# A change to a kernel

A Trainium2 kernel in Tile for eight cores. Each change is traced through the code before it is run; then its result is given, and at the end why.

## The inputs

From the reference program:

~~~python
kernel_name = 'mk_seq_preln_d1_jaxref_r8_a76617'
~~~

The reference program's inputs, by name, type and shape, before any split over the cores:

~~~text
L0_attn_x: bfloat16 [8, 512, 128]
L0_attn_Wq: bfloat16 [128, 128]
L0_attn_bq: bfloat16 [128]
L0_attn_Wk: bfloat16 [128, 128]
L0_attn_bk: bfloat16 [128]
L0_attn_Wv: bfloat16 [128, 128]
L0_attn_bv: bfloat16 [128]
L0_attn_Wo: bfloat16 [128, 128]
L0_attn_bo: bfloat16 [128]
L0_attn_head_mask: bfloat16 [16]
L0_ffn_Wfc_s: bfloat16 [128, 512]
L0_ffn_bfc_s: bfloat16 [512]
L0_ffn_Wproj_s: bfloat16 [512, 128]
L0_ffn_bproj_s: bfloat16 [128]
L0_ffn_Wr: bfloat16 [128, 8]
L0_ffn_Wfc: bfloat16 [8, 128, 512]
L0_ffn_bfc: bfloat16 [8, 512]
L0_ffn_Wproj: bfloat16 [8, 512, 128]
L0_ffn_bproj: bfloat16 [8, 128]
~~~

## The kernel

This version passes the check below.

~~~python
import concourse.bass as bass
import concourse.tile as tile
from concourse import mybir
import numpy as np
import ml_dtypes
from concourse.masks import make_identity
_N_CORES = 8
F32 = mybir.dt.float32
BF16 = mybir.dt.bfloat16
I32 = mybir.dt.int32
U32 = mybir.dt.uint32
ALU = mybir.AluOpType
ACT = mybir.ActivationFunctionType
PSUM = bass.MemoryType.PSUM
H, D, C = 16, 8, 128
T = 512
NT = 4
E = 8
NE = E + 1
HID = 512
EPS = 1e-5
SCALE = 1.0 / (8.0 ** 0.5)
SHIFT = 64.0 / SCALE
(O_ID, O_INDK, O_INDQ, O_BLK, O_PERM, O_GM, O_KM, O_QC, O_KC) = (
    0, 128, 256, 768, 896, 1024, 1028, 1032, 1033)
N_CONST = 1034
def _constants():
    p = np.arange(128)
    a = np.zeros((128, N_CONST), np.float32)
    a[p, O_ID + p] = 1.0
    h, d = p // 8, p % 8
    g, j = h // 4, h % 4
    a[p, O_INDK + 32 * j + g] = 1.0
    a[p, O_INDQ + 128 * g + 32 * j + 8] = -0.5
    r = p % 32
    a[p[r < 4], O_BLK + (p - r + 8)[r < 4]] = 1.0
    a[p, O_PERM + 32 * j + d] = 1.0
    for k in range(4):
        a[g == k, O_GM + k] = 1.0
        a[r == k, O_KM + k] = -0.5
    a[r == 8, O_QC] = SHIFT
    a[r == 8, O_KC] = 1.0
    return a.astype(ml_dtypes.bfloat16)
def input_shard_spec():
    return {"L0_attn_x": (("core_a", "core_b", "hbm"), None, None)}
def kernel(tc, ins, outs):
    nc = tc.nc
    out = outs[0][:, :, :]
    ins = {k: v[tuple(slice(None) for _ in v.shape)] for k, v in ins.items()}
    x = ins["L0_attn_x"]
    Wfc, Wproj = ins["L0_ffn_Wfc"], ins["L0_ffn_Wproj"]
    consts_t = nc.inline_tensor(_constants(), name="consts_t")
    consts = consts_t[:, :]
    with (
        tc.tile_pool(name="const", bufs=1) as cst,
        tc.tile_pool(name="work", bufs=1) as wk,
        tc.tile_pool(name="ptile", bufs=6) as pp,
        tc.tile_pool(name="htile", bufs=4) as hp,
        tc.tile_pool(name="small", bufs=2) as sm,
        tc.tile_pool(name="psS", bufs=3, space=PSUM) as psS,
        tc.tile_pool(name="psA", bufs=2, space=PSUM) as psA,
    ):
        x_sb = cst.tile([128, NT, C], BF16, name="x_sb")
        nc.sync.dma_start(out=x_sb[:], in_=x[0].rearrange("(p n) c -> p n c", n=NT))
        cb = cst.tile([128, N_CONST], BF16, name="cb")
        nc.scalar.dma_start(out=cb[:], in_=consts)
        wnat = cst.tile([128, 4, C], BF16, name="wnat")
        for i, nm in enumerate(("Wq", "Wk", "Wv", "Wo")):
            eng = nc.scalar if i < 2 else nc.sync
            eng.dma_start(out=wnat[:, i, :], in_=ins["L0_attn_" + nm][:, :])
        bqk = cst.tile([128, 2], BF16, name="bqk")
        nc.gpsimd.dma_start(out=bqk[:, 0:1], in_=ins["L0_attn_bq"].rearrange("(p o) -> p o", o=1))
        nc.gpsimd.dma_start(out=bqk[:, 1:2], in_=ins["L0_attn_bk"].rearrange("(p o) -> p o", o=1))
        bv_b = cst.tile([128, C], BF16, name="bv_b")
        nc.sync.dma_start(out=bv_b[:], in_=ins["L0_attn_bv"].partition_broadcast(128))
        bo_b = cst.tile([128, C], BF16, name="bo_b")
        nc.sync.dma_start(out=bo_b[:], in_=ins["L0_attn_bo"].partition_broadcast(128))
        hm = cst.tile([128, H], BF16, name="hm")
        nc.sync.dma_start(out=hm[:], in_=ins["L0_attn_head_mask"].partition_broadcast(128))
        wfc = cst.tile([128, NE, HID], BF16, name="wfc")
        w0b = cst.tile([128, NE, HID], BF16, name="w0b")
        wpj = cst.tile([128, NE, 4, C], BF16, name="wpj")
        wr = cst.tile([128, E], BF16, name="wr")
        wr0 = cst.tile([128, E], BF16, name="wr0")
        bpj = cst.tile([NE, C], BF16, name="bpj")
        nc.sync.dma_start(out=wfc[:, 0, :], in_=ins["L0_ffn_Wfc_s"][:, :])
        nc.sync.dma_start(out=wfc[:, 1:NE, :], in_=Wfc.rearrange("e c h -> c e h"))
        nc.sync.dma_start(out=w0b[:, 0, :], in_=ins["L0_ffn_Wfc_s"][0, :].partition_broadcast(128))
        nc.sync.dma_start(out=w0b[:, 1:NE, :], in_=Wfc[:, 0, :].partition_broadcast(128))
        nc.sync.dma_start(out=wr[:], in_=ins["L0_ffn_Wr"][:, :])
        nc.sync.dma_start(out=wr0[:], in_=ins["L0_ffn_Wr"][0, :].partition_broadcast(128))
        nc.sync.dma_start(out=bpj[0:E, :], in_=ins["L0_ffn_bproj"][:, :])
        nc.sync.dma_start(out=bpj[E:NE, :], in_=ins["L0_ffn_bproj_s"].rearrange("(o c) -> o c", o=1))
        nc.sync.dma_start(
            out=wpj[:, 0, :, :], in_=ins["L0_ffn_Wproj_s"].rearrange("(p j) c -> p j c", j=4)
        )
        nc.sync.dma_start(
            out=wpj[:, 1:NE, :, :], in_=Wproj.rearrange("e (p j) c -> p e j c", j=4)
        )
        ident = cb[:, O_ID : O_ID + 128]
        pidx = cst.tile([128, 1], I32, name="pidx")
        nc.gpsimd.iota(pidx[:], [[0, 1]], base=0, channel_multiplier=1)
        eio = cst.tile([128, E], F32, name="eio")
        nc.gpsimd.iota(eio[:], [[1, E]], base=0, channel_multiplier=0, allow_small_or_imprecise_dtypes=True)
        v_aug = cst.tile([128, NT, H, 10], BF16, name="v_aug")
        nc.gpsimd.memset(v_aug[:, :, :, 8:10], 1.0)
        cfq = cst.tile([128, 2], F32, name="cfq")
        nc.vector.tensor_copy(cfq[:], cb[:, O_QC : O_QC + 2])
        wpad = cst.tile([128, 2, H, 32], BF16, name="wpad")
        nc.gpsimd.memset(wpad[:], 0.0)
        bqkf = cst.tile([128, 2], F32, name="bqkf")
        nc.vector.tensor_copy(bqkf[:], bqk[:])
        bmask = cst.tile([128, 2, 4], BF16, name="bmask")
        for i in range(2):
            nc.vector.tensor_scalar(
                bmask[:, i, :], cb[:, O_GM : O_GM + 4], bqkf[:, i : i + 1], None, ALU.mult
            )
        wT = cst.tile([128, 4, C], BF16, name="wT")
        pw = psA.tile([128, 4, C], BF16, name="pw", tag="aux")
        for i in range(4):
            nc.tensor.transpose(pw[:, i, :], wnat[:, i, :], ident)
        nc.vector.tensor_copy(wT[:], pw[:])
        nc.vector.tensor_copy(
            wpad[:, :, :, 0:8], wT[:, 0:2, :].rearrange("c w (h d) -> c w h d", d=D)
        )
        xh = wk.tile([128, NT, C], BF16, name="xh")
        st = sm.tile([128, NT, 6], F32, name="st")
        mv = sm.tile([128, NT, 2], F32, name="mv")
        for n in range(NT):
            nc.vector.bn_stats(st[:, n, :], x_sb[:, n, :])
            nc.vector.bn_aggr(mv[:, n, :], st[:, n, :])
        epsc = cst.tile([128, 1], F32, name="epsc")
        nc.vector.memset(epsc[:], EPS)
        lnv = sm.tile([128, NT], F32, name="lnv")
        rstd = sm.tile([128, NT], F32, name="rstd")
        nc.scalar.activation(lnv[:], mv[:, :, 1], ACT.Ln, bias=epsc[:], scale=1.0)
        nc.scalar.activation(rstd[:], lnv[:], ACT.Exp, scale=-0.5)
        for n in range(NT):
            nc.vector.tensor_scalar(
                xh[:, n, :], x_sb[:, n, :], mv[:, n, 0:1], rstd[:, n : n + 1], ALU.subtract, ALU.mult
            )
        px = psA.tile([128, NT, C], BF16, name="px", tag="aux")
        for n in range(NT):
            nc.tensor.transpose(px[:, n, :], xh[:, n, :], ident)
        xT = wk.tile([128, T], BF16, name="xT")
        nc.vector.tensor_copy(xT[:], px[:].rearrange("p n c -> p (n c)"))
        qk = psS.tile([128, 2, T], F32, name="qk", tag="S")
        nc.tensor.matmul(qk[:, 1, :], lhsT=wT[:, 1, :], rhs=xT[:], start=True, stop=True)
        nc.tensor.matmul(qk[:, 0, :], lhsT=wT[:, 0, :], rhs=xT[:], start=True, stop=True)
        sq = wk.tile([128, 2, T], BF16, name="sq")
        nc.scalar.activation(sq[:, 1, :], qk[:, 1, :], ACT.Square, bias=bqkf[:, 1:2], scale=1.0)
        nc.scalar.activation(sq[:, 0, :], qk[:, 0, :], ACT.Square, bias=bqkf[:, 0:1], scale=1.0)
        kn = psS.tile([128, T], F32, name="kn", tag="S")
        nc.tensor.matmul(kn[:], lhsT=cb[:, O_INDK : O_INDK + 128], rhs=sq[:, 1, :], start=True, stop=True)
        pb0 = psA.tile([128, 2, 4], F32, name="pb0", tag="aux")
        perm = cb[:, O_PERM : O_PERM + 128]
        nc.tensor.matmul(pb0[:], lhsT=perm, rhs=bmask[:], start=True, stop=True)
        bias0 = wk.tile([128, 2, 4], F32, name="bias0")
        nc.vector.tensor_scalar(bias0[:, 0, :], pb0[:, 0, :], cfq[:, 0:1], None, ALU.add)
        nc.vector.tensor_scalar(bias0[:, 1, :], pb0[:, 1, :], cfq[:, 1:2], None, ALU.add)
        km = sm.tile([128, 1], F32, name="km")
        nc.vector.tensor_reduce(km[:], kn[:], mybir.AxisListType.X, ALU.max)
        kmm = sm.tile([128, 4], BF16, name="kmm")
        nc.vector.tensor_scalar(kmm[:], cb[:, O_KM : O_KM + 4], km[:], None, ALU.mult)
        pb1 = psA.tile([128, 4], F32, name="pb1", tag="aux")
        nc.tensor.matmul(pb1[:], lhsT=cb[:, O_BLK : O_BLK + 128], rhs=kmm[:], start=True, stop=True)
        biasq = wk.tile([128, 4], F32, name="biasq")
        nc.vector.tensor_tensor(biasq[:], pb1[:], bias0[:, 0, :], ALU.add)
        qT = wk.tile([128, 4, T], BF16, name="qT")
        kT = wk.tile([128, 4, T], BF16, name="kT")
        def qkgroup(g):
            pool, tag = (psS, "S") if g == 0 else (psA, "aux")
            pk = pool.tile([128, T], F32, name="pk", tag=tag)
            lw = wpad[:, 1, 4 * g : 4 * g + 4, :].rearrange("c h d -> c (h d)")
            nc.tensor.matmul(pk[:], lhsT=lw, rhs=xT[:], start=True, stop=True)
            if g == 0:
                nc.scalar.activation(kT[:, g, :], pk[:], ACT.Identity, bias=bias0[:, 1, g : g + 1], scale=1.0)
            else:
                nc.vector.tensor_scalar(kT[:, g, :], pk[:], bias0[:, 1, g : g + 1], None, ALU.add)
            pq = pool.tile([128, T], F32, name="pq", tag=tag)
            lw = wpad[:, 0, 4 * g : 4 * g + 4, :].rearrange("c h d -> c (h d)")
            nc.tensor.matmul(pq[:], lhsT=lw, rhs=xT[:], start=True, stop=False)
            nc.tensor.matmul(
                pq[:], lhsT=cb[:, O_INDQ + 128 * g : O_INDQ + 128 * (g + 1)], rhs=sq[:, 0, :],
                start=False, stop=True,
            )
            nc.vector.tensor_scalar(qT[:, g, :], pq[:], biasq[:, g : g + 1], None, ALU.add)
        qkgroup(0)
        pv = psS.tile([128, NT, C], F32, name="pv", tag="S")
        for n in range(NT):
            nc.tensor.matmul(
                pv[:, n, :], lhsT=xT[:, n * 128 : (n + 1) * 128], rhs=wT[:, 2, :], start=True, stop=True
            )
        for n in range(NT):
            nc.vector.tensor_tensor(
                v_aug[:, n, :, 0:8],
                pv[:, n, :].rearrange("p (h d) -> p h d", d=D),
                bv_b[:].rearrange("p (h d) -> p h d", d=D),
                ALU.add,
            )
        for g in range(1, 4):
            qkgroup(g)
        xb = wk.tile([128, NT, C], F32, name="xb")
        for n in range(NT):
            nc.gpsimd.tensor_tensor(xb[:, n, :], x_sb[:, n, :], bo_b[:], ALU.add)
        nc.vector.tensor_tensor(wfc[:], wfc[:], w0b[:], ALU.subtract)
        nc.vector.tensor_tensor(wr[:], wr[:], wr0[:], ALU.subtract)
        nc.sync.dma_start(out=wfc[0:1, 0, :], in_=ins["L0_ffn_bfc_s"].rearrange("(o h) -> o h", o=1))
        nc.sync.dma_start(out=wfc[0:1, 1:NE, :], in_=ins["L0_ffn_bfc"].rearrange("(o e) h -> o e h", o=1))
        mine = [wk.tile([128, 2, C], BF16, name=f"mine{hf}") for hf in range(2)]
        every = [wk.tile([128, 8, 2 * C], BF16, name=f"every{hf}") for hf in range(2)]
        state = [dict() for _ in range(2)]
        def attention(hf):
            q0 = hf * 256
            o = psA.tile([128, 2, H, 9], F32, name=f"o{hf}", tag="aux")
            first = True
            for m in range(4):
                for jp in range(2):
                    for kp in range(2):
                        s = psS.tile([128, 4, 256], F32, name="s", tag="S")
                        for b in range(2):
                            j = 2 * jp + b
                            for k2 in range(2):
                                kt = 2 * kp + k2
                                nc.tensor.matmul(
                                    s[:, 2 * b + k2, :],
                                    lhsT=kT[32 * j : 32 * j + 32, m, kt * 128 : (kt + 1) * 128],
                                    rhs=qT[32 * j : 32 * j + 32, m, q0 : q0 + 256],
                                    start=True,
                                    stop=True,
                                )
                        p = pp.tile([128, 4, 256], BF16, name="p", tag="p")
                        nc.scalar.activation(p[:], s[:], ACT.Exp, scale=SCALE)
                        for b in range(2):
                            h = 4 * m + 2 * jp + b
                            for k2 in range(2):
                                kt = 2 * kp + k2
                                for qt in range(2):
                                    last = m == 3 and jp == 1 and kp == 1 and b == 1 and k2 == 1 and qt == 1
                                    nc.tensor.matmul(
                                        o[:, qt, h, :],
                                        lhsT=p[:, 2 * b + k2, qt * 128 : (qt + 1) * 128],
                                        rhs=v_aug[:, kt, h, 0:9],
                                        start=first,
                                        stop=last,
                                        skip_group_check=True,
                                    )
                                    first = False
            state[hf]["o"] = o
        def post(hf):
            o = state[hf]["o"]
            rz = sm.tile([128, 2, H], F32, name="rz")
            nc.vector.reciprocal(rz[:], o[:, :, :, 8])
            on = sm.tile([128, 2, H, D], BF16, name="on")
            for qt in range(2):
                nc.vector.tensor_tensor(
                    on[:, qt],
                    o[:, qt, :, 0:8],
                    rz[:, qt, :].unsqueeze(2).to_broadcast([128, H, D]),
                    ALU.mult,
                )
            po = psA.tile([128, 2, C], BF16, name="po", tag="aux")
            for qt in range(2):
                nc.tensor.transpose(po[:, qt, :], on[:, qt].rearrange("p h d -> p (h d)"), ident)
            oT = sm.tile([128, 2, C], BF16, name="oT")
            nc.vector.tensor_copy(oT[:], po[:])
            pa = psA.tile([128, 2, C], F32, name="pa", tag="aux")
            for qt in range(2):
                nc.tensor.matmul(pa[:, qt, :], lhsT=oT[:, qt, :], rhs=woT[:], start=True, stop=True)
            acc = wk.tile([128, 2, C], F32, name=f"acc{hf}")
            nc.vector.tensor_tensor(acc[:], pa[:], xb[:, 2 * hf : 2 * hf + 2, :], ALU.add)
            st2 = sm.tile([128, 2, 6], F32, name="st2")
            mv2 = sm.tile([128, 2, 2], F32, name="mv2")
            for qt in range(2):
                nc.vector.bn_stats(st2[:, qt, :], acc[:, qt, :])
                nc.vector.bn_aggr(mv2[:, qt, :], st2[:, qt, :])
            ve = sm.tile([128, 2], F32, name="ve")
            nc.vector.tensor_scalar(ve[:], mv2[:, :, 1], EPS, None, ALU.add)
            vh = sm.tile([128, 2], F32, name="vh")
            nc.vector.tensor_scalar(vh[:], ve[:], -0.5, None, ALU.mult)
            y = sm.tile([128, 2], F32, name="y")
            nc.vector.tensor_scalar(
                y[:].bitcast(I32), ve[:].bitcast(I32), -0.5, float(0x5F3759DF), ALU.mult, ALU.add
            )
            t = sm.tile([128, 2], F32, name="t")
            for _ in range(3):
                nc.vector.tensor_tensor(t[:], y[:], y[:], ALU.mult)
                nc.vector.tensor_tensor(t[:], t[:], vh[:], ALU.mult)
                nc.vector.scalar_tensor_tensor(y[:], t[:], 1.5, y[:], ALU.add, ALU.mult)
            x2 = sm.tile([128, 2, C], BF16, name="x2")
            for qt in range(2):
                nc.vector.tensor_scalar(
                    x2[:, qt, :], acc[:, qt, :], mv2[:, qt, 0:1], y[:, qt : qt + 1], ALU.subtract, ALU.mult
                )
            nc.vector.memset(x2[:, :, 0:1], 1.0)
            p2 = psA.tile([128, 2, C], BF16, name="p2", tag="aux")
            for qt in range(2):
                nc.tensor.transpose(p2[:, qt, :], x2[:, qt, :], ident)
            x2T = wk.tile([128, 256], BF16, name=f"x2T{hf}")
            nc.vector.tensor_copy(x2T[:], p2[:].rearrange("p a c -> p (a c)"))
            state[hf].update(acc=acc, x2T=x2T)
        def router(hf):
            x2T = state[hf]["x2T"]
            pl = psA.tile([128, 2, E], F32, name="pl", tag="aux")
            for qt in range(2):
                nc.tensor.matmul(
                    pl[:, qt, :], lhsT=x2T[:, qt * 128 : (qt + 1) * 128], rhs=wr[:], start=True, stop=True
                )
            lg = sm.tile([128, 2, E], F32, name="lg")
            nc.vector.tensor_copy(lg[:], pl[:])
            mx = sm.tile([128, 2, 8], F32, name="mx")
            ix = sm.tile([128, 2, 8], U32, name="ix")
            for qt in range(2):
                nc.vector.max(mx[:, qt, :], lg[:, qt, :])
                nc.vector.max_index(ix[:, qt, :], mx[:, qt, :], lg[:, qt, :])
            ixf = sm.tile([128, 2, 2], F32, name="ixf")
            nc.vector.tensor_copy(ixf[:], ix[:, :, 0:2])
            df = sm.tile([128, 2], F32, name="df")
            nc.vector.tensor_tensor(df[:], mx[:, :, 0], mx[:, :, 1], ALU.subtract)
            th = sm.tile([128, 2], F32, name="th")
            nc.scalar.activation(th[:], df[:], ACT.Tanh, scale=0.5)
            w12 = sm.tile([128, 2, 2], F32, name="w12")
            nc.vector.tensor_scalar(w12[:, 0, :], th[:], 0.5, 0.5, ALU.mult, ALU.add)
            nc.vector.tensor_scalar(w12[:, 1, :], th[:], -0.5, 0.5, ALU.mult, ALU.add)
            ga = sm.tile([128, 2, E], F32, name="ga")
            gb = sm.tile([128, 2, E], F32, name="gb")
            for qt in range(2):
                nc.vector.tensor_scalar(
                    ga[:, qt, :], eio[:], ixf[:, qt, 0:1], w12[:, 0, qt : qt + 1], ALU.is_equal, ALU.mult
                )
                nc.vector.tensor_scalar(
                    gb[:, qt, :], eio[:], ixf[:, qt, 1:2], w12[:, 1, qt : qt + 1], ALU.is_equal, ALU.mult
                )
            gate = wk.tile([128, 2, E], F32, name=f"gate{hf}")
            nc.vector.tensor_tensor(gate[:], ga[:], gb[:], ALU.add)
            gbf = sm.tile([128, 2, NE], BF16, name="gbf")
            nc.vector.memset(gbf[:], 1.0)
            nc.vector.tensor_copy(gbf[:, :, 0:E], gate[:])
            pg = psA.tile([NE, 2, C], BF16, name="pg", tag="aux")
            for qt in range(2):
                nc.tensor.transpose(pg[:, qt, :], gbf[:, qt, :], ident)
            gT = wk.tile([NE, 2, C], BF16, name=f"gT{hf}")
            nc.vector.tensor_copy(gT[:], pg[:])
            state[hf].update(gate=gate, gT=gT)
        def fc(hf, e):
            x2T = state[hf]["x2T"]
            f = psS.tile([128, 4, 256], F32, name="f", tag="S")
            wv = wfc[:, e, :].rearrange("c (p j) -> c j p", j=4)
            for j in range(4):
                nc.tensor.matmul(f[:, j, :], lhsT=wv[:, j, :], rhs=x2T[:], start=True, stop=True)
            h = hp.tile([128, 4, 256], BF16, name="h", tag="h")
            nc.scalar.activation(h[:], f[:], ACT.Gelu_apprx_tanh)
            return h
        def proj(hf, e, h):
            pr = psA.tile([128, 2, C], F32, name="pr", tag="aux")
            for qt in range(2):
                for j in range(4):
                    nc.tensor.matmul(
                        pr[:, qt, :],
                        lhsT=h[:, j, qt * 128 : (qt + 1) * 128],
                        rhs=wpj[:, e, j, :],
                        start=(j == 0),
                        stop=(j == 3),
                    )
            acc, gate = state[hf]["acc"], state[hf].get("gate")
            if e == 0:
                nc.vector.tensor_tensor(acc[:], pr[:], acc[:], ALU.add)
            else:
                dst = mine[hf] if e == NE - 1 else acc
                for qt in range(2):
                    nc.vector.scalar_tensor_tensor(
                        dst[:, qt, :], pr[:, qt, :], gate[:, qt, e - 1 : e], acc[:, qt, :], ALU.mult, ALU.add
                    )
        def bias(hf):
            pb = psA.tile([128, 2, C], F32, name="pb", tag="aux")
            gT = state[hf]["gT"]
            for qt in range(2):
                nc.tensor.matmul(pb[:, qt, :], lhsT=gT[:, qt, :], rhs=bpj[:], start=True, stop=True)
            acc = state[hf]["acc"]
            nc.vector.tensor_tensor(acc[:], pb[:], acc[:], ALU.add)
        def moe(hf):
            for e in range(NE):
                h = fc(hf, e)
                if e == 0:
                    router(hf)
                proj(hf, e, h)
                if e == 1:
                    bias(hf)
        hmx = cst.tile([128, 1], F32, name="hmx")
        hsel = cst.tile([128, H], F32, name="hsel")
        hio = cst.tile([128, H], F32, name="hio")
        nc.gpsimd.iota(hio[:], [[1, H]], base=0, channel_multiplier=0, allow_small_or_imprecise_dtypes=True)
        ph = cst.tile([128, 1], I32, name="ph")
        nc.vector.tensor_scalar(ph[:], pidx[:], 3, None, ALU.logical_shift_right)
        phf = cst.tile([128, 1], F32, name="phf")
        nc.vector.tensor_copy(phf[:], ph[:])
        nc.vector.scalar_tensor_tensor(
            hsel[:], hio[:], phf[:], hm[:], ALU.is_equal, ALU.mult, accum_out=hmx[:]
        )
        woT = cst.tile([128, C], BF16, name="woT")
        nc.vector.tensor_scalar(woT[:], wT[:, 3, :], hmx[:], None, ALU.mult)
        attention(0)
        attention(1)
        post(0)
        post(1)
        moe(0)
        moe(1)
        with tc.collective(
            replica_groups=[list(range(8))], shared_outs=[e[:] for e in every], sems=2
        ) as cc:
            for hf in range(2):
                cc.remote_dma_broadcast_einops(
                    every[hf][:],
                    mine[hf][:].rearrange("p n c -> p (n c)"),
                    remote_sem=cc.sems[hf],
                    repeat="R p f -> S p R f",
                )
            for hf in range(2):
                cc.wait_inc(cc.sems[hf], 16, acquire=[every[hf][:]])
        ov = out.rearrange("r (p a n) c -> a p r (n c)", a=2, n=2)
        for hf in range(2):
            nc.sync.dma_start(out=ov[hf], in_=every[hf][:])
~~~

## The check

Each version is built for the chip and then run in the instruction-level simulator with its race detector on. The run must end, and the outputs must be finite and agree with the reference within bounds. A version can fail by a data race, a semaphore race, a deadlock, NaN or inf, wrong values, a read of memory that it has not written, or a refusal by the build. The simulator fills memory that was never written with NaN and refuses most reads of bytes that still belong to an earlier tile. Tile gives a tile its slot at its first write; tiles of one tag take their slots in the order in which the code first writes them, while other ready work may be reordered; a deadlock over slots is found when the kernel is built.

## Change 1, to the kernel above

~~~diff
--- before.py
+++ after.py
@@ -20,26 +20,26 @@
 HID = 512
 EPS = 1e-5
 SCALE = 1.0 / (8.0 ** 0.5)
-SHIFT = 64.0 / SCALE
-(O_ID, O_INDK, O_INDQ, O_BLK, O_PERM, O_GM, O_KM, O_QC, O_KC) = (
-    0, 128, 256, 768, 896, 1024, 1028, 1032, 1033)
-N_CONST = 1034
+SHIFT = 72.0 / SCALE
+(O_INDK, O_INDQ, O_PERM, O_GM, O_BC, O_SEL, O_HS, O_EIO) = (0, 512, 1024, 1152, 1156, 1164, 1168, 1184)
+N_CONST = 1192
 def _constants():
     p = np.arange(128)
     a = np.zeros((128, N_CONST), np.float32)
-    a[p, O_ID + p] = 1.0
     h, d = p // 8, p % 8
     g, j = h // 4, h % 4
-    a[p, O_INDK + 32 * j + g] = 1.0
-    a[p, O_INDQ + 128 * g + 32 * j + 8] = -0.5
     r = p % 32
-    a[p[r < 4], O_BLK + (p - r + 8)[r < 4]] = 1.0
+    a[p, O_INDK + 128 * g + 32 * j + 8] = -0.5
+    a[p, O_INDQ + 128 * g + 32 * j + 9] = -0.5
     a[p, O_PERM + 32 * j + d] = 1.0
     for k in range(4):
         a[g == k, O_GM + k] = 1.0
-        a[r == k, O_KM + k] = -0.5
-    a[r == 8, O_QC] = SHIFT
-    a[r == 8, O_KC] = 1.0
+        a[p == 32 * k + 8, O_SEL + k] = -1.0
+    a[r == 8, O_BC : O_BC + 4] = 1.0
+    a[r == 9, O_BC : O_BC + 4] = SHIFT
+    a[r == 9, O_BC + 4 : O_BC + 8] = 1.0
+    a[p, O_HS + h] = 1.0
+    a[:, O_EIO : O_EIO + 8] = np.arange(8)
     return a.astype(ml_dtypes.bfloat16)
 def input_shard_spec():
     return {"L0_attn_x": (("core_a", "core_b", "hbm"), None, None)}
@@ -60,19 +60,25 @@
         tc.tile_pool(name="psS", bufs=3, space=PSUM) as psS,
         tc.tile_pool(name="psA", bufs=2, space=PSUM) as psA,
     ):
+        zero = cst.tile([128, T], BF16, name="zero")
+        nc.vector.memset(zero[:], 0.0)
+        identt = cst.tile([128, 128], BF16, name="ident")
+        make_identity(nc, identt[:])
+        ident = identt[:]
         x_sb = cst.tile([128, NT, C], BF16, name="x_sb")
         nc.sync.dma_start(out=x_sb[:], in_=x[0].rearrange("(p n) c -> p n c", n=NT))
+        wnat = cst.tile([128, 4, C], BF16, name="wnat")
+        nc.scalar.dma_start(out=wnat[:, 1, :], in_=ins["L0_attn_Wk"][:, :])
+        nc.sync.dma_start(out=wnat[:, 0, :], in_=ins["L0_attn_Wq"][:, :])
         cb = cst.tile([128, N_CONST], BF16, name="cb")
+        bqk = cst.tile([128, 2], BF16, name="bqk")
+        nc.scalar.dma_start(out=bqk[:, 1:2], in_=ins["L0_attn_bk"].rearrange("(p o) -> p o", o=1))
+        nc.sync.dma_start(out=bqk[:, 0:1], in_=ins["L0_attn_bq"].rearrange("(p o) -> p o", o=1))
         nc.scalar.dma_start(out=cb[:], in_=consts)
-        wnat = cst.tile([128, 4, C], BF16, name="wnat")
-        for i, nm in enumerate(("Wq", "Wk", "Wv", "Wo")):
-            eng = nc.scalar if i < 2 else nc.sync
-            eng.dma_start(out=wnat[:, i, :], in_=ins["L0_attn_" + nm][:, :])
-        bqk = cst.tile([128, 2], BF16, name="bqk")
-        nc.gpsimd.dma_start(out=bqk[:, 0:1], in_=ins["L0_attn_bq"].rearrange("(p o) -> p o", o=1))
-        nc.gpsimd.dma_start(out=bqk[:, 1:2], in_=ins["L0_attn_bk"].rearrange("(p o) -> p o", o=1))
+        nc.sync.dma_start(out=wnat[:, 2, :], in_=ins["L0_attn_Wv"][:, :])
         bv_b = cst.tile([128, C], BF16, name="bv_b")
         nc.sync.dma_start(out=bv_b[:], in_=ins["L0_attn_bv"].partition_broadcast(128))
+        nc.sync.dma_start(out=wnat[:, 3, :], in_=ins["L0_attn_Wo"][:, :])
         bo_b = cst.tile([128, C], BF16, name="bo_b")
         nc.sync.dma_start(out=bo_b[:], in_=ins["L0_attn_bo"].partition_broadcast(128))
         hm = cst.tile([128, H], BF16, name="hm")
@@ -83,138 +89,183 @@
         wr = cst.tile([128, E], BF16, name="wr")
         wr0 = cst.tile([128, E], BF16, name="wr0")
         bpj = cst.tile([NE, C], BF16, name="bpj")
+        nc.sync.dma_start(out=wr[:], in_=ins["L0_ffn_Wr"][:, :])
+        nc.sync.dma_start(out=wr0[:], in_=ins["L0_ffn_Wr"][0, :].partition_broadcast(128))
+        nc.sync.dma_start(out=bpj[0:E, :], in_=ins["L0_ffn_bproj"][:, :])
+        nc.sync.dma_start(out=bpj[E:NE, :], in_=ins["L0_ffn_bproj_s"].rearrange("(o c) -> o c", o=1))
         nc.sync.dma_start(out=wfc[:, 0, :], in_=ins["L0_ffn_Wfc_s"][:, :])
         nc.sync.dma_start(out=wfc[:, 1:NE, :], in_=Wfc.rearrange("e c h -> c e h"))
         nc.sync.dma_start(out=w0b[:, 0, :], in_=ins["L0_ffn_Wfc_s"][0, :].partition_broadcast(128))
         nc.sync.dma_start(out=w0b[:, 1:NE, :], in_=Wfc[:, 0, :].partition_broadcast(128))
-        nc.sync.dma_start(out=wr[:], in_=ins["L0_ffn_Wr"][:, :])
-        nc.sync.dma_start(out=wr0[:], in_=ins["L0_ffn_Wr"][0, :].partition_broadcast(128))
-        nc.sync.dma_start(out=bpj[0:E, :], in_=ins["L0_ffn_bproj"][:, :])
-        nc.sync.dma_start(out=bpj[E:NE, :], in_=ins["L0_ffn_bproj_s"].rearrange("(o c) -> o c", o=1))
         nc.sync.dma_start(
             out=wpj[:, 0, :, :], in_=ins["L0_ffn_Wproj_s"].rearrange("(p j) c -> p j c", j=4)
         )
         nc.sync.dma_start(
             out=wpj[:, 1:NE, :, :], in_=Wproj.rearrange("e (p j) c -> p e j c", j=4)
         )
-        ident = cb[:, O_ID : O_ID + 128]
-        pidx = cst.tile([128, 1], I32, name="pidx")
-        nc.gpsimd.iota(pidx[:], [[0, 1]], base=0, channel_multiplier=1)
-        eio = cst.tile([128, E], F32, name="eio")
-        nc.gpsimd.iota(eio[:], [[1, E]], base=0, channel_multiplier=0, allow_small_or_imprecise_dtypes=True)
-        v_aug = cst.tile([128, NT, H, 10], BF16, name="v_aug")
-        nc.gpsimd.memset(v_aug[:, :, :, 8:10], 1.0)
-        cfq = cst.tile([128, 2], F32, name="cfq")
-        nc.vector.tensor_copy(cfq[:], cb[:, O_QC : O_QC + 2])
         wpad = cst.tile([128, 2, H, 32], BF16, name="wpad")
-        nc.gpsimd.memset(wpad[:], 0.0)
+        nc.gpsimd.memset(wpad[:, 1], 0.0)
+        nc.gpsimd.memset(wpad[:, 0], 0.0)
+        ones = cst.tile([128, 128], BF16, name="ones")
+        nc.gpsimd.memset(ones[:], 1.0)
+        warm = psS.tile([128, 2, T], F32, name="warm", tag="S")
+        for i in range(8):
+            nc.tensor.matmul(warm[:, 0, :], lhsT=zero[:, 0:128], rhs=zero[:], start=True, stop=True)
+        xh = wk.tile([128, NT, C], BF16, name="xh")
+        xT = wk.tile([128, T], BF16, name="xT")
+        wT = cst.tile([128, 4, C], BF16, name="wT")
         bqkf = cst.tile([128, 2], F32, name="bqkf")
-        nc.vector.tensor_copy(bqkf[:], bqk[:])
         bmask = cst.tile([128, 2, 4], BF16, name="bmask")
+        bias0 = wk.tile([128, 2, 4], F32, name="bias0")
+        def layernorm(dst, src, n, tagn):
+            st = sm.tile([128, n, 6], F32, name="st" + tagn)
+            mv = sm.tile([128, n, 2], F32, name="mv" + tagn)
+            for i in range(n):
+                nc.vector.bn_stats(st[:, i, :], src[:, i, :])
+                nc.vector.bn_aggr(mv[:, i, :], st[:, i, :])
+            rstd = sm.tile([128, n], F32, name="rstd" + tagn)
+            nc.gpsimd.tensor_scalar(rstd[:], mv[:, :, 1], EPS, -0.5, ALU.add, ALU.pow)
+            for i in range(n):
+                nc.vector.tensor_scalar(
+                    dst[:, i, :], src[:, i, :], mv[:, i, 0:1], rstd[:, i : i + 1], ALU.subtract, ALU.mult
+                )
+        def wtrans(idx):
+            pw = psA.tile([128, len(idx), C], BF16, name="pw", tag="aux")
+            for k, i in enumerate(idx):
+                nc.tensor.transpose(pw[:, k, :], wnat[:, i, :], ident)
+            return pw
+        def xtrans(hf):
+            px = psA.tile([128, 2, C], BF16, name="px", tag="aux")
+            for k in range(2):
+                nc.tensor.transpose(px[:, k, :], xh[:, 2 * hf + k, :], ident)
+            nc.vector.tensor_copy(xT[:, 256 * hf : 256 * hf + 256], px[:].rearrange("p n c -> p (n c)"))
+        layernorm(xh[:, 0:2, :], x_sb[:, 0:2, :], 2, "a")
+        pw = wtrans((0, 1))
+        nc.scalar.activation(wT[:, 0:2, :], pw[:], ACT.Copy)
+        nc.scalar.activation(wpad[:, 1, :, 0:8], pw[:, 1, :].rearrange("c (h d) -> c h d", d=D), ACT.Copy)
+        nc.scalar.activation(wpad[:, 0, :, 0:8], pw[:, 0, :].rearrange("c (h d) -> c h d", d=D), ACT.Copy)
+        nc.gpsimd.tensor_copy(bqkf[:], bqk[:])
+        xtrans(0)
+        layernorm(xh[:, 2:4, :], x_sb[:, 2:4, :], 2, "b")
         for i in range(2):
-            nc.vector.tensor_scalar(
+            nc.gpsimd.tensor_scalar(
                 bmask[:, i, :], cb[:, O_GM : O_GM + 4], bqkf[:, i : i + 1], None, ALU.mult
             )
-        wT = cst.tile([128, 4, C], BF16, name="wT")
-        pw = psA.tile([128, 4, C], BF16, name="pw", tag="aux")
-        for i in range(4):
-            nc.tensor.transpose(pw[:, i, :], wnat[:, i, :], ident)
-        nc.vector.tensor_copy(wT[:], pw[:])
-        nc.vector.tensor_copy(
-            wpad[:, :, :, 0:8], wT[:, 0:2, :].rearrange("c w (h d) -> c w h d", d=D)
+        pb0 = psA.tile([128, 8], F32, name="pb0", tag="aux")
+        nc.tensor.matmul(
+            pb0[:], lhsT=cb[:, O_PERM : O_PERM + 128], rhs=bmask[:].rearrange("p a b -> p (a b)"),
+            start=True, stop=True,
         )
-        xh = wk.tile([128, NT, C], BF16, name="xh")
-        st = sm.tile([128, NT, 6], F32, name="st")
-        mv = sm.tile([128, NT, 2], F32, name="mv")
-        for n in range(NT):
-            nc.vector.bn_stats(st[:, n, :], x_sb[:, n, :])
-            nc.vector.bn_aggr(mv[:, n, :], st[:, n, :])
-        epsc = cst.tile([128, 1], F32, name="epsc")
-        nc.vector.memset(epsc[:], EPS)
-        lnv = sm.tile([128, NT], F32, name="lnv")
-        rstd = sm.tile([128, NT], F32, name="rstd")
-        nc.scalar.activation(lnv[:], mv[:, :, 1], ACT.Ln, bias=epsc[:], scale=1.0)
-        nc.scalar.activation(rstd[:], lnv[:], ACT.Exp, scale=-0.5)
-        for n in range(NT):
-            nc.vector.tensor_scalar(
-                xh[:, n, :], x_sb[:, n, :], mv[:, n, 0:1], rstd[:, n : n + 1], ALU.subtract, ALU.mult
-            )
-        px = psA.tile([128, NT, C], BF16, name="px", tag="aux")
-        for n in range(NT):
-            nc.tensor.transpose(px[:, n, :], xh[:, n, :], ident)
-        xT = wk.tile([128, T], BF16, name="xT")
-        nc.vector.tensor_copy(xT[:], px[:].rearrange("p n c -> p (n c)"))
-        qk = psS.tile([128, 2, T], F32, name="qk", tag="S")
-        nc.tensor.matmul(qk[:, 1, :], lhsT=wT[:, 1, :], rhs=xT[:], start=True, stop=True)
-        nc.tensor.matmul(qk[:, 0, :], lhsT=wT[:, 0, :], rhs=xT[:], start=True, stop=True)
-        sq = wk.tile([128, 2, T], BF16, name="sq")
-        nc.scalar.activation(sq[:, 1, :], qk[:, 1, :], ACT.Square, bias=bqkf[:, 1:2], scale=1.0)
-        nc.scalar.activation(sq[:, 0, :], qk[:, 0, :], ACT.Square, bias=bqkf[:, 0:1], scale=1.0)
-        kn = psS.tile([128, T], F32, name="kn", tag="S")
-        nc.tensor.matmul(kn[:], lhsT=cb[:, O_INDK : O_INDK + 128], rhs=sq[:, 1, :], start=True, stop=True)
-        pb0 = psA.tile([128, 2, 4], F32, name="pb0", tag="aux")
-        perm = cb[:, O_PERM : O_PERM + 128]
-        nc.tensor.matmul(pb0[:], lhsT=perm, rhs=bmask[:], start=True, stop=True)
-        bias0 = wk.tile([128, 2, 4], F32, name="bias0")
-        nc.vector.tensor_scalar(bias0[:, 0, :], pb0[:, 0, :], cfq[:, 0:1], None, ALU.add)
-        nc.vector.tensor_scalar(bias0[:, 1, :], pb0[:, 1, :], cfq[:, 1:2], None, ALU.add)
-        km = sm.tile([128, 1], F32, name="km")
-        nc.vector.tensor_reduce(km[:], kn[:], mybir.AxisListType.X, ALU.max)
-        kmm = sm.tile([128, 4], BF16, name="kmm")
-        nc.vector.tensor_scalar(kmm[:], cb[:, O_KM : O_KM + 4], km[:], None, ALU.mult)
-        pb1 = psA.tile([128, 4], F32, name="pb1", tag="aux")
-        nc.tensor.matmul(pb1[:], lhsT=cb[:, O_BLK : O_BLK + 128], rhs=kmm[:], start=True, stop=True)
-        biasq = wk.tile([128, 4], F32, name="biasq")
-        nc.vector.tensor_tensor(biasq[:], pb1[:], bias0[:, 0, :], ALU.add)
+        nc.vector.tensor_tensor(
+            bias0[:].rearrange("p a b -> p (a b)"), pb0[:], cb[:, O_BC : O_BC + 8], ALU.add
+        )
         qT = wk.tile([128, 4, T], BF16, name="qT")
         kT = wk.tile([128, 4, T], BF16, name="kT")
+        sq = wk.tile([128, 2, T], BF16, name="sq")
+        qk = psS.tile([128, 2, T], F32, name="qk", tag="S")
+        pkq0 = psS.tile([128, 2, T], F32, name="pkq0", tag="S")
+        def proj_in(dst, w, hf, first, last):
+            cols = slice(256 * hf, 256 * hf + 256)
+            nc.tensor.matmul(dst[:, w, cols], lhsT=wT[:, w, :], rhs=xT[:, cols], start=first, stop=last,
+                             skip_group_check=True)
+        def padded(dst, w, g, cols, first):
+            lw = wpad[:, w, 4 * g : 4 * g + 4, :].rearrange("c h d -> c (h d)")
+            nc.tensor.matmul(dst, lhsT=lw, rhs=xT[:, cols], start=first, stop=False, skip_group_check=True)
+        def aug(dst, w, g, cols, last):
+            o_ = (O_INDQ, O_INDK)[w] + 128 * g
+            nc.tensor.matmul(dst, lhsT=cb[:, o_ : o_ + 128], rhs=sq[:, w, cols], start=False, stop=last,
+                             skip_group_check=True)
+        def evac(w, g, cols, src, eng):
+            dst = (qT, kT)[w][:, g, cols]
+            b = bias0[:, w, g : g + 1]
+            if eng is nc.scalar:
+                nc.scalar.activation(dst, src, ACT.Identity, bias=b, scale=1.0)
+            else:
+                eng.tensor_scalar(dst, src, b, None, ALU.add)
+        for hf in range(2):
+            cols = slice(256 * hf, 256 * hf + 256)
+            if hf == 1:
+                xtrans(1)
+            for w in (1, 0):
+                proj_in(qk, w, hf, hf == 0, hf == 1)
+                nc.scalar.activation(
+                    sq[:, w, cols], qk[:, w, cols], ACT.Square, bias=bqkf[:, w : w + 1], scale=1.0
+                )
+            for w in (1, 0):
+                padded(pkq0[:, w, cols], w, 0, cols, hf == 0)
+            for w in (1, 0):
+                aug(pkq0[:, w, cols], w, 0, cols, hf == 1)
+                evac(w, 0, cols, pkq0[:, w, cols], nc.vector)
+        full = slice(0, T)
         def qkgroup(g):
-            pool, tag = (psS, "S") if g == 0 else (psA, "aux")
-            pk = pool.tile([128, T], F32, name="pk", tag=tag)
-            lw = wpad[:, 1, 4 * g : 4 * g + 4, :].rearrange("c h d -> c (h d)")
-            nc.tensor.matmul(pk[:], lhsT=lw, rhs=xT[:], start=True, stop=True)
-            if g == 0:
-                nc.scalar.activation(kT[:, g, :], pk[:], ACT.Identity, bias=bias0[:, 1, g : g + 1], scale=1.0)
-            else:
-                nc.vector.tensor_scalar(kT[:, g, :], pk[:], bias0[:, 1, g : g + 1], None, ALU.add)
-            pq = pool.tile([128, T], F32, name="pq", tag=tag)
-            lw = wpad[:, 0, 4 * g : 4 * g + 4, :].rearrange("c h d -> c (h d)")
-            nc.tensor.matmul(pq[:], lhsT=lw, rhs=xT[:], start=True, stop=False)
-            nc.tensor.matmul(
-                pq[:], lhsT=cb[:, O_INDQ + 128 * g : O_INDQ + 128 * (g + 1)], rhs=sq[:, 0, :],
-                start=False, stop=True,
+            for w in (1, 0):
+                pk = psA.tile([128, T], F32, name="pk", tag="aux")
+                padded(pk[:], w, g, full, True)
+                aug(pk[:], w, g, full, True)
+                evac(w, g, full, pk[:], nc.vector)
+        v_aug = cst.tile([128, NT, H, 10], BF16, name="v_aug")
+        v_sb = wk.tile([128, NT, C], BF16, name="v_sb")
+        kmin = wk.tile([128, 4], F32, name="kmin")
+        kms = wk.tile([128, 4, 4], BF16, name="kms")
+        wkey = wk.tile([128, 4, NT, 4], F32, name="wkey")
+        sel = cb[:, O_SEL : O_SEL + 4]
+        def values():
+            pw2 = wtrans((2, 3))
+            nc.vector.tensor_copy(wT[:, 2:4, :], pw2[:])
+            pv = psA.tile([128, NT, C], F32, name="pv", tag="aux")
+            for n in range(NT):
+                nc.tensor.matmul(
+                    pv[:, n, :], lhsT=xT[:, n * 128 : (n + 1) * 128], rhs=wT[:, 2, :], start=True, stop=True
+                )
+            nc.vector.tensor_tensor(
+                v_sb[:], pv[:], bv_b[:].unsqueeze(1).to_broadcast([128, NT, C]), ALU.add
             )
-            nc.vector.tensor_scalar(qT[:, g, :], pq[:], biasq[:, g : g + 1], None, ALU.add)
-        qkgroup(0)
-        pv = psS.tile([128, NT, C], F32, name="pv", tag="S")
-        for n in range(NT):
-            nc.tensor.matmul(
-                pv[:, n, :], lhsT=xT[:, n * 128 : (n + 1) * 128], rhs=wT[:, 2, :], start=True, stop=True
-            )
-        for n in range(NT):
-            nc.vector.tensor_tensor(
-                v_aug[:, n, :, 0:8],
-                pv[:, n, :].rearrange("p (h d) -> p h d", d=D),
-                bv_b[:].rearrange("p (h d) -> p h d", d=D),
-                ALU.add,
-            )
-        for g in range(1, 4):
-            qkgroup(g)
+        def weights(gs):
+            n = len(gs)
+            pkw = psA.tile([128, n, NT, 4], F32, name="pkw", tag="aux")
+            for i, g in enumerate(gs):
+                nc.vector.tensor_reduce(kmin[:, g : g + 1], kT[:, g, :], mybir.AxisListType.X, ALU.min)
+                nc.vector.tensor_scalar(kms[:, g, :], sel, kmin[:, g : g + 1], -1.0, ALU.mult, ALU.mult)
+                nc.tensor.matmul(
+                    pkw[:, i], lhsT=ones[:], rhs=kms[:, g, :].unsqueeze(1).to_broadcast([128, NT, 4]),
+                    start=(i == 0), stop=False, skip_group_check=True,
+                )
+                for kt in range(NT):
+                    nc.tensor.matmul(
+                        pkw[:, i, kt, :], lhsT=kT[:, g, kt * 128 : (kt + 1) * 128], rhs=sel,
+                        start=False, stop=(i == n - 1 and kt == NT - 1), skip_group_check=True,
+                    )
+            g0 = gs[0]
+            nc.scalar.activation(wkey[:, g0 : g0 + n], pkw[:], ACT.Exp, scale=SCALE)
+            for g in gs:
+                nc.vector.tensor_tensor(
+                    v_aug[:, :, 4 * g : 4 * g + 4, 0:8],
+                    v_sb[:, :, 32 * g : 32 * g + 32].rearrange("p n (h d) -> p n h d", d=D),
+                    wkey[:, g].unsqueeze(3).to_broadcast([128, NT, 4, D]),
+                    ALU.mult,
+                )
+                nc.vector.tensor_copy(v_aug[:, :, 4 * g : 4 * g + 4, 8], wkey[:, g])
         xb = wk.tile([128, NT, C], F32, name="xb")
         for n in range(NT):
             nc.gpsimd.tensor_tensor(xb[:, n, :], x_sb[:, n, :], bo_b[:], ALU.add)
-        nc.vector.tensor_tensor(wfc[:], wfc[:], w0b[:], ALU.subtract)
-        nc.vector.tensor_tensor(wr[:], wr[:], wr0[:], ALU.subtract)
-        nc.sync.dma_start(out=wfc[0:1, 0, :], in_=ins["L0_ffn_bfc_s"].rearrange("(o h) -> o h", o=1))
-        nc.sync.dma_start(out=wfc[0:1, 1:NE, :], in_=ins["L0_ffn_bfc"].rearrange("(o e) h -> o e h", o=1))
+        def fold():
+            nc.vector.tensor_tensor(wr[:], wr[:], wr0[:], ALU.subtract)
+            for e in range(NE):
+                nc.vector.tensor_tensor(wfc[:, e, :], wfc[:, e, :], w0b[:, e, :], ALU.subtract)
+            nc.sync.dma_start(out=wfc[0:1, 0, :], in_=ins["L0_ffn_bfc_s"].rearrange("(o h) -> o h", o=1))
+            nc.sync.dma_start(
+                out=wfc[0:1, 1:NE, :], in_=ins["L0_ffn_bfc"].rearrange("(o e) h -> o e h", o=1)
+            )
         mine = [wk.tile([128, 2, C], BF16, name=f"mine{hf}") for hf in range(2)]
         every = [wk.tile([128, 8, 2 * C], BF16, name=f"every{hf}") for hf in range(2)]
         state = [dict() for _ in range(2)]
-        def attention(hf):
+        def attention(hf, m0, m1):
             q0 = hf * 256
-            o = psA.tile([128, 2, H, 9], F32, name=f"o{hf}", tag="aux")
-            first = True
-            for m in range(4):
+            if m0 == 0:
+                state[hf]["o"] = psA.tile([128, 2, H, 9], F32, name=f"o{hf}", tag="aux")
+            o = state[hf]["o"]
+            first = m0 == 0
+            for m in range(m0, m1):
                 for jp in range(2):
                     for kp in range(2):
                         s = psS.tile([128, 4, 256], F32, name="s", tag="S")
@@ -246,7 +297,6 @@
                                         skip_group_check=True,
                                     )
                                     first = False
-            state[hf]["o"] = o
         def post(hf):
             o = state[hf]["o"]
             rz = sm.tile([128, 2, H], F32, name="rz")
@@ -269,29 +319,8 @@
                 nc.tensor.matmul(pa[:, qt, :], lhsT=oT[:, qt, :], rhs=woT[:], start=True, stop=True)
             acc = wk.tile([128, 2, C], F32, name=f"acc{hf}")
             nc.vector.tensor_tensor(acc[:], pa[:], xb[:, 2 * hf : 2 * hf + 2, :], ALU.add)
-            st2 = sm.tile([128, 2, 6], F32, name="st2")
-            mv2 = sm.tile([128, 2, 2], F32, name="mv2")
-            for qt in range(2):
-                nc.vector.bn_stats(st2[:, qt, :], acc[:, qt, :])
-                nc.vector.bn_aggr(mv2[:, qt, :], st2[:, qt, :])
-            ve = sm.tile([128, 2], F32, name="ve")
-            nc.vector.tensor_scalar(ve[:], mv2[:, :, 1], EPS, None, ALU.add)
-            vh = sm.tile([128, 2], F32, name="vh")
-            nc.vector.tensor_scalar(vh[:], ve[:], -0.5, None, ALU.mult)
-            y = sm.tile([128, 2], F32, name="y")
-            nc.vector.tensor_scalar(
-                y[:].bitcast(I32), ve[:].bitcast(I32), -0.5, float(0x5F3759DF), ALU.mult, ALU.add
-            )
-            t = sm.tile([128, 2], F32, name="t")
-            for _ in range(3):
-                nc.vector.tensor_tensor(t[:], y[:], y[:], ALU.mult)
-                nc.vector.tensor_tensor(t[:], t[:], vh[:], ALU.mult)
-                nc.vector.scalar_tensor_tensor(y[:], t[:], 1.5, y[:], ALU.add, ALU.mult)
             x2 = sm.tile([128, 2, C], BF16, name="x2")
-            for qt in range(2):
-                nc.vector.tensor_scalar(
-                    x2[:, qt, :], acc[:, qt, :], mv2[:, qt, 0:1], y[:, qt : qt + 1], ALU.subtract, ALU.mult
-                )
+            layernorm(x2, acc, 2, "c")
             nc.vector.memset(x2[:, :, 0:1], 1.0)
             p2 = psA.tile([128, 2, C], BF16, name="p2", tag="aux")
             for qt in range(2):
@@ -326,10 +355,10 @@
             gb = sm.tile([128, 2, E], F32, name="gb")
             for qt in range(2):
                 nc.vector.tensor_scalar(
-                    ga[:, qt, :], eio[:], ixf[:, qt, 0:1], w12[:, 0, qt : qt + 1], ALU.is_equal, ALU.mult
+                    ga[:, qt, :], cb[:, O_EIO : O_EIO + E], ixf[:, qt, 0:1], w12[:, 0, qt : qt + 1], ALU.is_equal, ALU.mult
                 )
                 nc.vector.tensor_scalar(
-                    gb[:, qt, :], eio[:], ixf[:, qt, 1:2], w12[:, 1, qt : qt + 1], ALU.is_equal, ALU.mult
+                    gb[:, qt, :], cb[:, O_EIO : O_EIO + E], ixf[:, qt, 1:2], w12[:, 1, qt : qt + 1], ALU.is_equal, ALU.mult
                 )
             gate = wk.tile([128, 2, E], F32, name=f"gate{hf}")
             nc.vector.tensor_tensor(gate[:], ga[:], gb[:], ALU.add)
@@ -381,28 +410,30 @@
         def moe(hf):
             for e in range(NE):
                 h = fc(hf, e)
-                if e == 0:
-                    router(hf)
                 proj(hf, e, h)
                 if e == 1:
                     bias(hf)
+        woT = cst.tile([128, C], BF16, name="woT")
         hmx = cst.tile([128, 1], F32, name="hmx")
         hsel = cst.tile([128, H], F32, name="hsel")
-        hio = cst.tile([128, H], F32, name="hio")
-        nc.gpsimd.iota(hio[:], [[1, H]], base=0, channel_multiplier=0, allow_small_or_imprecise_dtypes=True)
-        ph = cst.tile([128, 1], I32, name="ph")
-        nc.vector.tensor_scalar(ph[:], pidx[:], 3, None, ALU.logical_shift_right)
-        phf = cst.tile([128, 1], F32, name="phf")
-        nc.vector.tensor_copy(phf[:], ph[:])
+        attention(0, 0, 1)
+        values()
+        weights((0,))
+        for g in range(1, 4):
+            qkgroup(g)
+        weights((1, 2, 3))
+        attention(0, 1, 4)
         nc.vector.scalar_tensor_tensor(
-            hsel[:], hio[:], phf[:], hm[:], ALU.is_equal, ALU.mult, accum_out=hmx[:]
+            hsel[:], hm[:], 1.0, cb[:, O_HS : O_HS + H], ALU.mult, ALU.mult, accum_out=hmx[:]
         )
-        woT = cst.tile([128, C], BF16, name="woT")
         nc.vector.tensor_scalar(woT[:], wT[:, 3, :], hmx[:], None, ALU.mult)
-        attention(0)
-        attention(1)
+        fold()
+        attention(1, 0, 1)
         post(0)
+        router(0)
+        attention(1, 1, 4)
         post(1)
+        router(1)
         moe(0)
         moe(1)
         with tc.collective(
~~~

### Trace

1. Hunks in order.
- Constants: SHIFT goes to 72/SCALE, a new column map is used, N_CONST is 1192.
- Loads: the `zero`, `identt`, `wnat`, `bqk` and `cb` loads are reordered. The old `v_aug` tile with its `memset(v_aug[:, :, :, 8:10], 1.0)` is gone, as are `pidx`, `eio` and `cfq`.
- Front: `warm` (tag S), a helper `layernorm`, `wtrans`/`xtrans` (tag aux), `pb0`, and `qk` and `pkq0` (tag S) filled in halves.
- `qkgroup` uses tag aux. `v_aug` is declared later; `v_sb`, `kmin`, `kms`, `wkey` are new; `values()` and `weights(gs)` are new functions.
- `fold()` wraps the weight subtraction.
- `attention(hf, m0, m1)` is split, with `o` created when `m0 == 0`.
- `post` uses `layernorm`; the router takes `cb[:, O_EIO...]`; `moe` loses `router`.
- Tail: a new call order begins with `attention(0, 0, 1)`.

2. Constants. The last block is O_EIO = 1184 with 8 columns, ending at 1192 = N_CONST. O_BC covers 1156..1163, O_SEL 1164..1167, O_HS 1168..1183. There is no overlap. `aug` for q writes row 32j+9 and for k row 32j+8. `bias0` adds 1 to q row 8, SHIFT to q row 9 and 1 to k row 9. The score is q·k - 0.5|k|² - 0.5|q|² + SHIFT, and a factor exp(SCALE·0.5|k|²) per key must be restored on the values. The algebra is sound provided `v_aug` carries `wkey`.

3. Front accesses. `zero` and `identt` are written before `warm` and `wtrans` read them. `warm` is [128,2,512] fp32, 4 KiB, two banks; tag S has three such slots (6 banks) and tag aux two one-bank slots, 8 banks in all. `layernorm` on gpsimd reads `mv` and writes `rstd`, both SBUF, so the PSUM rule for GpSimd is not touched. `bmask` on gpsimd reads `cb` and `bqkf`, also SBUF. `bqkf` is written by `nc.gpsimd.tensor_copy(bqkf[:], bqk[:])` before its readers. `wT[:, 0:2]` and `wpad` are written from `pw` by ScalarE before use; the wpad memsets precede them.

4. Accumulation in halves. Does the second half of `qk[:, w]` add to stale data? Each `w` is 512 fp32, one bank. At hf = 0 `start` is true and clears the bits of the whole bank; columns 0..255 get their bits set. At hf = 1 `start` is false, columns 256..511 have clear bits, so they are overwritten. The Trainium skill's PSUM page states that a matmul without `first_mm` overwrites where the bit is clear. The same holds for `pkq0`: `padded` at hf = 1 overwrites columns 256..511, then `aug` adds. Evacuation of half 0 shares the bank with later TensorE writes, but Tile serialises a same-bank pair of two engines within a tile. This closes.

5. `weights`. For gs = (1,2,3), `pkw` is [128,3,4,4] fp32, 192 bytes, one bank. Only i = 0 starts; for i = 1 the `ones` matmul meets clear bits in its own 16 columns and overwrites, and the four kt matmuls add. `kms` is sel·kmin·(-1); at row 32k+8 sel is -1, giving kmin = -0.5·max|k|². The kT product gives +0.5|k|², so the exponent is at most about 0. This is finite.

6. Now who writes `v_aug`? The old kernel wrote it by memset and by the `pv` additions before any `attention` call. In the new text the only writers are inside `weights`: `nc.vector.tensor_tensor(v_aug[:, :, 4 * g : 4 * g + 4, 0:8], ...)` and `nc.vector.tensor_copy(v_aug[:, :, 4 * g : 4 * g + 4, 8], wkey[:, g])`. No memset remains. The question is whether each head is written before it is read.

7. Run the tail by hand. The first call is `attention(0, 0, 1)`: hf = 0, m = 0. First trip jp = 0, kp = 0: `s` is filled from kT and qT group 0, which `pkq0` supplied; `p` is the exponential. Then b = 0, h = 0, k2 = 0, kt = 0, qt = 0: `nc.tensor.matmul(o[:, 0, 0, :], lhsT=p[:, 0, 0:128], rhs=v_aug[:, 0, 0, 0:9], start=True ...)`. In the diff the PV matmuls remain inside this loop; the hunk alters only the creation of `o`, `first` and the range of `m`.

8. A middle trip, jp = 0, kp = 1, b = 1, k2 = 0: h = 1, kt = 2, reading `v_aug[:, 2, 1, 0:9]`. The last trip, jp = 1, kp = 1, b = 1, k2 = 1, qt = 1: h = 3, kt = 3. In all, 32 reads cover heads 0..3 of every key tile. After that call come `values()`, which in SBUF writes only `wT[:, 2:4]` and `v_sb`, and `weights((0,))`, whose writes for g = 0 fill heads 0..3.

9. Could the scheduler move the writes ahead of these reads? Tile records dependencies in the order in which the code is traced. The matmul read precedes the write, so the edge is a write-after-read: `weights((0,))` must wait for the PV matmuls. Reordering cannot turn this round. No line before `attention(0, 0, 1)` writes any byte of `v_aug`, and the tile has had no first write, hence not even a slot. The read is of memory never written, on every schedule.

10. Later calls. `attention(0, 1, 4)` follows `weights((1, 2, 3))`, so m = 1..3 read written heads. `attention(1, 0, 1)` reads heads 0..3 after `weights((0,))`. Only the first call is early.

11. Slots of tag aux. `o0` is held from the first call to `post(0)`. `pw2`, `pv`, `pkw` and the `pk` tiles pass one at a time through the other slot, each evacuated before the next is needed. `o1` then takes that slot; in `post(0)` `po` waits for `o0`, whose readers `rz` and `on` come first. `pa`, `p2`, `pl`, `pg` follow singly. No cycle appears.

12. Rest. `fold` subtracts, then the bias DMAs overwrite row 0 of `wfc`, ordered by tracked writes. `hsel` reads `hm` and `cb`, both loaded. `woT` precedes `post(0)`; `router(0)` follows `post(0)`, which sets `x2T`; `gate` and `gT` exist before `moe`. These close.

13. Weighing: one certain fault, the 32 PV reads of `v_aug` in `attention(0, 0, 1)` ahead of its only writers. If the bytes were reached, NaN would spread through `o0`, but the unwritten read comes first. A refusal by the builder over a tile with no slot is the nearest alternative. The forecast is a failure as a read of memory never written.

Verdict before the run: it reads memory that it has not written, or goes out of bounds (chance of passing: 3 in 100).

### Result

The version was refused by the build.

~~~text
AssertionError: tensor_scalar on nc.gpsimd: op0=add and op1=pow must each be one of bypass, add, subtract, mult, max, min, is_equal, is_gt, is_ge, is_le, is_lt, the Pool engine's TENSOR_SCALAR op set (neuron-cc: NCC_IXCG966 "Instruction engine check failed (Pool)"; a bit-vector op pair is a Vector-engine-only form there, NCC_IBIR766). not_equal and the bit-vector ops run on nc.vector.tensor_scalar; divide, pow, mod and abs_max on neither engine's tensor_scalar
~~~

## Trying a fix

The assertion refuses `tensor_scalar` on `nc.gpsimd` with op0=add and op1=pow: `pow` is outside the listed Pool set, and the message excludes it on both engines' `tensor_scalar`. Change 1's `layernorm` issues it for `rstd` on its first call, tag "a"; "b" and "c" share that line. The other Pool `tensor_scalar`, for `bmask`, uses only `mult`. Moving the line to VectorE would be refused too, so the repair must compute (variance + EPS) to the power -0.5 otherwise. The Newton sequence that the change removed from `post` does that with accepted operations, and one copy in the helper serves all three calls. Steps 6 to 9 found a second fault, which this refusal came before: `attention(0, 0, 1)` reads `v_aug` ahead of `values()` and `weights((0,))`. Placing that call after both supplies heads 0 to 3.

~~~diff
--- before.py
+++ after.py
@@ -125,5 +125,16 @@
                 nc.vector.bn_aggr(mv[:, i, :], st[:, i, :])
             rstd = sm.tile([128, n], F32, name="rstd" + tagn)
-            nc.gpsimd.tensor_scalar(rstd[:], mv[:, :, 1], EPS, -0.5, ALU.add, ALU.pow)
+            ve = sm.tile([128, n], F32, name="ve" + tagn)
+            nc.vector.tensor_scalar(ve[:], mv[:, :, 1], EPS, None, ALU.add)
+            vh = sm.tile([128, n], F32, name="vh" + tagn)
+            nc.vector.tensor_scalar(vh[:], ve[:], -0.5, None, ALU.mult)
+            nc.vector.tensor_scalar(
+                rstd[:].bitcast(I32), ve[:].bitcast(I32), -0.5, float(0x5F3759DF), ALU.mult, ALU.add
+            )
+            t = sm.tile([128, n], F32, name="t" + tagn)
+            for _ in range(3):
+                nc.vector.tensor_tensor(t[:], rstd[:], rstd[:], ALU.mult)
+                nc.vector.tensor_tensor(t[:], t[:], vh[:], ALU.mult)
+                nc.vector.scalar_tensor_tensor(rstd[:], t[:], 1.5, rstd[:], ALU.add, ALU.mult)
             for i in range(n):
                 nc.vector.tensor_scalar(
@@ -417,7 +428,7 @@
         hmx = cst.tile([128, 1], F32, name="hmx")
         hsel = cst.tile([128, H], F32, name="hsel")
-        attention(0, 0, 1)
         values()
         weights((0,))
+        attention(0, 0, 1)
         for g in range(1, 4):
             qkgroup(g)
~~~

The Newton lines were accepted in the earlier version and use only `mult` and `add`; three steps converge from the bit-pattern guess. With the moved call every head is written before its read, and `pw2`, `pv` and `pkw` pass through the two aux slots before `o0` takes one. The remaining risk is what the refusal hid: half-bank reads of `qk` and `pkq0` inside open groups, the never-read `warm` tile, and the new Pool operations. Passing is more likely than not. Chance of passing: 74 in 100.

The patched version passed the check.

The run confirms the patch as a whole: the build accepts it and the check passes; it was not run on a chip. It cures the refusal and the early read of `v_aug`. Neither hunk was run alone. It gives up the change's one-instruction root on the Pool engine and the first attention call's place ahead of `values()` and `weights((0,))`, so those 32 PV products now wait for `wkey`.

## Why change 1 failed

The rule that decides the first fault comes from the message: each op of a Pool `tensor_scalar` must be in the listed set, and the build tests this before anything runs. Before the change the front took the root with `ACT.Ln` and `ACT.Exp`, and `post` with a bit trick and three Newton rounds, so no `pow` was asked for.

The second fault has its own rule, from the check: memory must be written before it is read, and Tile keeps the traced order of a read and a later write of the same bytes. The `memset` and the `pv` additions ahead of all attention calls gave `v_aug` its contents before the change.

On a chip. The build refuses this version, so no program exists and nothing reaches a chip.

The trace in hindsight. Step 3 stopped short. It said "`layernorm` on gpsimd reads `mv` and writes `rstd`, both SBUF, so the PSUM rule for GpSimd is not touched". It tested only where the operands lie; the legality of `ALU.pow` for that engine's `tensor_scalar` was assumed. The added line prints engine, instruction and both ops, and `pow` stands nowhere in the kernel before the change, so nothing there supported it.

Step 13 then counted one certain fault where there were two, and ranked a read at run time first, although the build meets every instruction earlier; its alternative, a refusal over a tile with no slot, was the wrong refusal. A slip without effect is in step 1: it counts `zero` and `identt` among reordered loads, but the change adds both, and `memset` and `make_identity` fill them.

The second fault, in steps 6 to 9, stands by the code, and the count of 32 reads is right. No run showed it by itself: the build stopped first, and the patched version moves the call and mends the root together.

To carry over. When a change moves arithmetic into a `tensor_scalar` on `nc.gpsimd`, check each op against that instruction's op set as well as the operands' memory. `pow` is refused there and on `nc.vector.tensor_scalar`; the Newton form on VectorE, built from `mult` and `add`, was accepted in this case.
